# A change to a kernel

A Trainium2 kernel in raw Bass. Each change is traced through the code before it is run; then its result is given, and at the end why.

## The inputs

From the reference program:

~~~python
kernel_name = 'mk_adj_preln_d4_adj_r2_c0e44f'
~~~

The reference program's inputs, by name, type and shape:

~~~text
x: float32 [8, 1024, 128]
adj: float32 [8, 1024, 1024]
L0_gnn_epsilon: float32 []
L0_gnn_W1: float32 [128, 512]
L0_gnn_b1: float32 [512]
L0_gnn_rms_weight: float32 [512]
L0_gnn_W2: float32 [512, 128]
L0_gnn_b2: float32 [128]
L1_gnn_W: float32 [128, 128]
L1_gnn_conv_w: float32 [4]
L1_gnn_conv_b: float32 [1]
L2_gnn_w_se: float32 [3, 128]
L2_gnn_b_se: float32 [3]
L2_gnn_conv1_w: float32 [128, 128, 1]
L2_gnn_bn1_g: float32 [128]
L2_gnn_bn1_b: float32 [128]
L2_gnn_bn1_m: float32 [128]
L2_gnn_bn1_v: float32 [128]
L2_gnn_conv2_w: float32 [128, 128, 17]
L2_gnn_bn2_g: float32 [128]
L2_gnn_bn2_b: float32 [128]
L2_gnn_bn2_m: float32 [128]
L2_gnn_bn2_v: float32 [128]
L2_gnn_w_msg: float32 [128, 128]
L2_gnn_b_msg: float32 [128]
L2_gnn_w_ih: float32 [384, 256]
L2_gnn_b_ih: float32 [384]
L2_gnn_w_hh: float32 [384, 128]
L2_gnn_b_hh: float32 [384]
L3_gnn_W1: float32 [128, 128]
L3_gnn_W2: float32 [128, 128]
L3_gnn_w3: float32 [256, 1]
~~~

## The kernel

This version passes the check below. Parts that the changes do not touch are left out, as marked.

~~~python
from contextlib import ExitStack
import concourse.bass as bass
from concourse import mybir
ALU = mybir.AluOpType
ACT = mybir.ActivationFunctionType
F32 = mybir.dt.float32
F32R = mybir.dt.float32r
BF16 = mybir.dt.bfloat16
P = 128
B, N, D, H = 8, 1024, 128, 512
NB = N // P
HALF = N // 2
HB = NB // 2
HC = H // P
# ... lines 15 to 19 left out
W_MLP1, W_MLP2, W_HOP, W_CONV1, W_CONV2 = 0, HC, 2 * HC, 2 * HC + 1, 2 * HC + 2
# ... lines 21 to 27 left out
COLS = dict(b1=(0, HC), rms=(4, HC), b2=(8, 1), bn1=(9, 4), bn2=(13, 4), bih=(17, 3), bhh=(20, 3),
# ... lines 29 to 33 left out
        self.sem, self.per = ctx.enter_context(nc.semaphore(name)), per
    def at(self, b, n):
        return self.sem, b * self.per + n
def order():
    p = [("p_load",)] + [("p_ln", 0, t) for t in range(3)] + [("p_h0t", t) for t in range(2)]
    for k in range(NB + 1):
        p += [("p_adj", k)] if k < NB else []
        p += [("p_prod0", k - 1)] if k > 0 else []
    p += [("p_deg",)] + [("p_agg", t) for t in range(3)]
    z = [[("p_z", f, c) for c in range(HC)] for f in range(2)]
    rms = [[("p_rms", f, t) for t in range(3)] for f in range(2)]
    silu = [[("p_silu", f, t) for t in range(9)] for f in range(2)]
    p += z[0] + rms[0] + silu[0][:3] + z[1][:2] + silu[0][3:6] + z[1][2:] + silu[0][6:] + rms[1] + silu[1]
# ... lines 47 to 52 stand in the diff
    for f in range(2):
        q += [("q_conv2", f, t) for t in range(len(TAP_PARTS))] + [("q_xc", f, t) for t in range(3)]
# ... lines 55 to 63 stand in the diff
                q += [("q_edge", s // 2 - 1, v) for v in (4, 5)]
# ... lines 65 to 71 stand in the diff
        while n < len(p) and places[n] <= m:
            out.append(p[n])
            n += 1
        out += q[m:m + 1]
    return out
BODY = beside(P_STEPS, Q_STEPS, [round(n * len(Q_STEPS) / len(P_STEPS)) for n in range(len(P_STEPS))]) + P_LAST
def build(nc, x, adj, adj_t, wpack, l3pack, cpack, cols, out):
    ctx = ExitStack()
    with ctx:
        base = (nc.sbuf_base + 63) // 64 * 64
        top = [base]
        def room(nbytes):
# ... lines 84 to 86 left out
        def tile(name, shape, dt, at=None):
            n = 4 if dt in (F32, F32R) else 2
            for s in shape[1:]:
                n *= s
            return nc.alloc_sbuf_tensor_at(name, shape, dt, offset=room(n) if at is None else at)
# ... lines 92 to 106 left out
        row_in = tile("row_in", [P, 2, N], F32)
# ... lines 108 to 110 left out
        at = room(KB4)
        hrow = tile("hrow", [P, N], F32, at)
        th = tile("th", [P, 2, HALF], F32, at)
        at = room(KB4)
        ta = tile("ta", [P, N], F32, at)
        sqt = tile("sqt", [P, HALF], F32, at + 4 * HALF)
        at = room(HC * HALF * 4)
        zb = tile("zb", [P, HC, HALF], F32, at)
# ... lines 119 to 121 left out
        at = room(KB4)
        s_hi = tile("s_hi", [P, 2, HALF], F32R, at)
        s_lo = tile("s_lo", [P, 2, HALF], F32R)
# ... lines 125 to 128 left out
        at = room(2 * KB4)
# ... lines 130 to 134 left out
        at = room(4 * WIDE * 2 + 2 * KB4)
# ... lines 136 to 144 left out
        a_lo = tile("a_lo", [P, 3, HALF], F32R, at3)
# ... lines 146 to 149 left out
        at = room(KB4)
        t1 = tile("t1", [P, N], F32, at)
        urep = tile("urep", [P, N], F32, at)
        at = room(2 * KB4 + 2 * HALF * 4)
        hq = tile("hq", [P, N], F32, at)
        tmp1 = tile("tmp1", [P, N], F32, at)
        tmp2 = tile("tmp2", [P, N], F32, at + KB4)
        a_f = tile("a_f", [P, 3, HALF], F32, at)
        a_hi = tile("a_hi", [P, 3, HALF], F32R, at + 12 * HALF)
        gate = tile("gate", [P, 3, HALF], F32, at)
        pre = tile("pre", [P, 2, N], F32, at)
        ot = tile("ot", [P, HALF], F32, at + 2 * KB4)
        stat = [tile(f"stat{s}", [P, NB, 6], F32) for s in "pq"]
        mv = [tile(f"mv{s}", [P, NB, 2], F32) for s in "pq"]
        ve = [tile(f"ve{s}", [P, NB], F32) for s in "pq"]
        rstd = [tile(f"rstd{s}", [P, NB], F32) for s in "pq"]
        ve4 = tile("ve4", [P, HB], F32)
# ... lines 167 to 173 stand in the diff
        psum3 = tile("psum3", [P, NB], F32)
        rinv = tile("rinv", [P, NB], F32)
        carrier = tile("carrier", [P, 2], F32)
        nc_left = nc.sbuf_usable_end - top[0]
        assert nc_left >= 0, nc_left
        ident, ones = const[:, C_ID, :], const[:, C_ONE, :]
        def psum(name):
            return ctx.enter_context(nc.psum_tensor(name, [P, 2, HALF], F32))
        acc_p, tr_p, acc_q, tr_q = psum("acc_p"), psum("tr_p"), psum("acc_q"), psum("tr_q")
        def flat(t):
            return t[:, :, :].rearrange("p f n -> p (f n)")
        def blocks(t):
# ... lines 186 to 198 left out
        S = {}
        def sig(name, per=1):
            S[name] = Signal(ctx, nc, name, per)
            return S[name]
# ... lines 203 to 206 left out
        row_got = [sig(f"row_got{s}", 16 * NB) for s in range(2)]
        out_sent = sig("out_sent", 16)
        LN = [dict(stats=sig(f"ln{i}_stats"), mean=sig(f"ln{i}_mean"), var=sig(f"ln{i}_var"),
                   rstd=sig(f"ln{i}_rstd"), scaled=sig(f"ln{i}_scaled"), h=sig(f"ln{i}_h")) for i in range(4)]
# ... lines 211 to 216 left out
        z_done = sig("z_done", 2 * HC); zb_ok = sig("zb_ok", 2 * HC); sq_ok = sig("sq_ok", 2 * HC)
        sq_added = sig("sq_added", 2 * (HC - 1))
        ms_done = sig("ms_done", 2); ms_read = sig("ms_read", 2); r4_ok = sig("r4_ok", 2); diag_ok = sig("diag_ok", 2)
        rep_done = sig("rep_done", 2); u_ok = sig("u_ok", 2 * HC); th_ok = sig("th_ok", 2 * HC)
        silu_ok = sig("silu_ok", 2 * HC); s_hi_ok = sig("s_hi_ok", 2 * HC); s_lo_ok = sig("s_lo_ok", 2 * HC)
        w2_done = sig("w2_done", 2 * HC); y0_ok = sig("y0_ok", 2)
        y0_turned = sig("y0_turned"); x1_ok = sig("x1_ok")
        hop_copied = sig("hop_copied", 2 * HOPS); hop_turned = sig("hop_turned", 2 * HOPS)
        hop_scaled = sig("hop_scaled", 2 * HOPS); hop_ok = sig("hop_ok", 2 * HOPS)
        yt_turned = sig("yt_turned"); l1_done = sig("l1_done"); l1_biased = sig("l1_biased"); l1_leaky = sig("l1_leaky")
        rdeg_ok = sig("rdeg_ok"); x2_ok = sig("x2_ok")
        ht_turned = sig("ht_turned", 2); ht32_ok = sig("ht32_ok"); ht_hi_ok = sig("ht_hi_ok", 2); ht_lo_ok = sig("ht_lo_ok", 2)
        s_done = sig("s_done"); s_ok = sig("s_ok"); ss_ok = sig("ss_ok"); ss_hi_ok = sig("ss_hi_ok"); ss_lo_ok = sig("ss_lo_ok")
        rl_done = sig("rl_done"); r32_ok = sig("r32_ok"); l32_ok = sig("l32_ok"); r_hi_ok = sig("r_hi_ok"); l_hi_ok = sig("l_hi_ok")
# ... lines 231 to 237 stand in the diff
        gate_done = sig("gate_done", 2); gate_th = sig("gate_th", 2); gate_r = sig("gate_r", 2); gate_n_in = sig("gate_n_in", 2)
# ... lines 239 to 245 stand in the diff
        block = ctx.enter_context(nc.Block())
        def walk(eng, steps):
            def go(names, bp, bq):
                for name, *args in names:
                    if name in steps:
                        steps[name](bp if name[0] == "p" else bq, *args)
            go(P_STEPS + P_LAST, 0, None)
            with eng.Fori(1, B) as i:
                go(BODY, i, i - 1)
            go(Q_STEPS, None, B - 1)
        @block.sync
        def _(sp):
# ... lines 258 to 264 left out
            def p_adj(b, k):
# ... lines 266 to 268 left out
            def q_ker(b, u):
                if u % 2 == 1 or u >= 2 * NB:
                    return
                m = u // 2
                if m >= 2:
                    sp.wait_ge(*a_m_ok.at(b, 2 * (m - 1)))
                else:
                    sp.wait_ge(*x2_ok.at(b, 1))
                sp.dma_start(row_in[:, m % 2, :], adj_t[b, m * P:(m + 1) * P, :]).then_inc(row_got[m % 2].sem, 16)
            def q_att(b, i, t):
                if t != 0:
                    return
                if i >= 2:
                    sp.wait_ge(*mask_ok.at(b, i - 1))
                else:
                    sp.wait_ge(*a_m_ok.at(b, 2 * (NB - 1 + i)))
                sp.dma_start(row_in[:, i % 2, :], adj[b, i * P:(i + 1) * P, :]).then_inc(row_got[i % 2].sem, 16)
# ... lines 286 to 289 left out
            walk(sp, dict(p_load=p_load, p_adj=p_adj, q_ker=q_ker, q_att=q_att, q_edge=q_edge))
            sp.wait_ge(*out_sent.at(B, 0))
        @block.gpsimd
        def _(pool):
# ... lines 294 to 297 left out
            def ln(b, i, t):
# ... lines 299 to 303 left out
            def p_adj(b, k):
                pool.wait_ge(*adj_got[k % 2].at(b, 16 * (k // 2 + 1)))
                if k == 1:
                    pool.wait_ge(*x2_ok.at(b, 0))
                    pool.tensor_tensor(dacc[:, :], adj_in[:, 0, :], adj_in[:, 1, :], ALU.add).then_inc(deg_added.sem, 2)
                if k > 1:
                    pool.wait_ge(*deg_added.at(b, k))
                    pool.tensor_tensor(dacc[:, :], dacc[:, :], adj_in[:, k % 2, :], ALU.add).then_inc(deg_added.sem, 1)
            def p_z(b, f, c):
                if c > 0:
                    pool.wait_ge(*sq_ok.at(b, HC * f + c + 1))
                    pool.tensor_tensor(sqsum[:, :], sqsum[:, :], sqt[:, :], ALU.add).then_inc(sq_added.sem, 1)
            def p_rms(b, f, t):
# ... lines 317 to 328 stand in the diff
            act.activation(w_hi[:, 0:NW_IN, :], stage_w[:, :, :], ACT.Copy).then_inc(w_hi_ok.sem, 1)
            act.activation(pat[:, :, :], const[:, C_PL:C_PR + 1, :], ACT.Copy).then_inc(set_act.sem, 1)
            def ln(b, i, t):
                h = hrow if i < 2 else hq
                if t == 1:
                    act.wait_ge(*LN[i]["scaled"].at(b, 1))
                    act.activation(h[:, :], h[:, :], ACT.Relu).then_inc(LN[i]["h"].sem, 1)
                    if i != 2:
                        act.wait_ge(*LN[i]["h"].at(b, 1))
                    if i == 0:
                        act.activation(y_hi[:, :], h[:, :], ACT.Copy).then_inc(y_hi_ok.sem, 1)
                    if i == 1:
                        act.activation(y_hi[:, :], h[:, :], ACT.Identity, scale=c_("hop", HOPS)).then_inc(y_hi_ok.sem, 1)
                    if i == 3:
                        act.activation(g_hi[:, :], h[:, :], ACT.Copy).then_inc(h3_hi_ok.sem, 1)
            def p_adj(b, k):
# ... lines 345 to 349 left out
            def p_h0t(b, t):
                if t == 1:
                    act.wait_ge(*h0_turned.at(b, 1))
                    act.activation(ta[:, :], flat(tr_p), ACT.Identity, scale=c_("eps")).then_inc(eh_ok.sem, 1)
# ... lines 354 to 357 left out
            def p_z(b, f, c):
                act.wait_ge(*z_done.at(b, HC * f + c + 1))
# ... lines 360 to 364 left out
                act.activation(zb[:, c, :], tr_p[:, c % 2, :], ACT.Identity, bias=c_("b1", c)).then_inc(zb_ok.sem, 1)
                if c > 1:
                    act.wait_ge(*sq_added.at(b, (HC - 1) * f + c - 1))
                dst = sqsum[:, :] if c == 0 else sqt[:, :]
                act.activation(dst, tr_p[:, c % 2, :], ACT.Square, bias=c_("b1", c)).then_inc(sq_ok.sem, 1)
            def p_silu(b, f, t):
                if t in (0, 4):
                    for c in (t // 2, t // 2 + 1):
                        act.wait_ge(*u_ok.at(b, HC * f + c + 1))
                        if HC * f + c >= 2:
                            act.wait_ge(*s_lo_ok.at(b, HC * f + c - 1))
                        act.activation(th[:, c % 2, :], zb[:, c, :], ACT.Tanh).then_inc(th_ok.sem, 1)
                if t in (2, 6):
                    for c in ((t - 2) // 2, (t - 2) // 2 + 1):
                        act.wait_ge(*silu_ok.at(b, HC * f + c + 1))
                        if HC * f + c >= 2:
                            act.wait_ge(*w2_done.at(b, HC * f + c - 1))
                        act.activation(s_hi[:, c % 2, :], th[:, c % 2, :], ACT.Copy).then_inc(s_hi_ok.sem, 1)
                if t == 8:
                    act.wait_ge(*w2_done.at(b, HC * (f + 1)))
                    act.activation(ta[:, fs(f)], acc_p[:, 1, :], ACT.Identity, bias=c_("b2")).then_inc(y0_ok.sem, 1)
# ... lines 386 to 395 left out
            def p_out(b, t):
                if t == 1:
                    act.wait_ge(*l1_done.at(b, 1))
                    act.activation(tg[:, :], flat(acc_p), ACT.Identity, bias=c_("hop_b")).then_inc(l1_biased.sem, 1)
# ... lines 400 to 405 left out
            def q_s(b, t):
                if t == 1:
                    act.wait_ge(*s_done.at(b, 1))
                    act.activation(tmp1[:, :], flat(acc_q), ACT.Square, bias=c_("bse")).then_inc(ss_ok.sem, 1)
                    act.activation(t1[:, :], flat(acc_q), ACT.Identity, bias=c_("bse")).then_inc(s_ok.sem, 1)
                    act.wait_ge(*ss_ok.at(b, 1))
                    act.activation(ss_hi[:, :], tmp1[:, :], ACT.Copy).then_inc(ss_hi_ok.sem, 1)
                if t == 5:
                    act.wait_ge(*r32_ok.at(b, 1))
                    act.activation(ker_r[:, :], tmp1[:, :], ACT.Copy).then_inc(r_hi_ok.sem, 1)
                    act.wait_ge(*l32_ok.at(b, 1))
                    act.activation(ker_l[:, :], tmp2[:, :], ACT.Copy).then_inc(l_hi_ok.sem, 1)
            def q_msg(b, t):
                if t == 2:
                    act.wait_ge(*msg_b.at(b, 1))
                    act.activation(g_hi[:, :], t1[:, :], ACT.Relu).then_inc(msg_hi_ok.sem, 1)
            def q_ker(b, s):
# ... lines 423 to 429 stand in the diff
                    act.wait_ge(*a_m_ok.at(b, u + 1))
                    if u >= 3:
                        act.wait_ge(*ker_done.at(b, u - 2))
                    act.activation(a_hi[:, u % 3, :], a_f[:, u % 3, :], ACT.Copy).then_inc(a_hi_ok.sem, 1)
            def q_nmp(b, t):
                if t == 0:
                    act.wait_ge(*ker_done.at(b, 2 * NB))
                    act.activation(nmp_hi[:, :], flat(acc_q), ACT.Copy).then_inc(nmp_hi_ok.sem, 1)
            def q_conv1(b, t):
                if t == 1:
                    act.wait_ge(*c1_done.at(b, 1))
                    act.activation(t1[:, :], flat(tr_q), ACT.Relu, bias=x_(X_B1), scale=x_(X_SC1)).then_inc(c1_f_ok.sem, 1)
# ... lines 442 to 449 left out
            def q_gru(b, f, t):
                if t == 1:
                    act.wait_ge(*gate_done.at(b, f + 1))
                    if f == 1:
                        act.wait_ge(*gru_ok.at(b, 1))
                    act.activation(gate[:, 0, :], tr_q[:, 0, :], ACT.Tanh, bias=x_(X_BR), scale=0.5)
                    act.activation(gate[:, 2, :], acc_q[:, 1, :], ACT.Identity, bias=x_(X_BHN), scale=0.5)
                    act.activation(gate[:, 1, :], tr_q[:, 1, :], ACT.Tanh, bias=x_(X_BZ), scale=0.5).then_inc(gate_th.sem, 1)
                if t == 3:
                    act.wait_ge(*gate_n_in.at(b, f + 1))
                    act.activation(gate[:, 2, :], gate[:, 2, :], ACT.Tanh, bias=c_("bih", 2)).then_inc(gate_n.sem, 1)
            def q_rep(b, t):
                if t == 1:
                    act.wait_ge(*rep_s_done.at(b, 1))
                    act.activation(urep[:, :], flat(tr_q), ACT.Copy).then_inc(rep_s_ok.sem, 1)
# ... lines 465 to 473 stand in the diff
            def q_edge(b, q, v):
                if v < 4:
                    n = 4 * q + v
                    act.wait_ge(*p_turned.at(b, n + 1))
                    if n >= 2:
                        act.wait_ge(*edge_done.at(b, n - 1))
                    act.activation(pt_hi[:, n % 2, :], tr_q[:, n % 2, :], ACT.Copy).then_inc(pt_hi_ok.sem, 1)
                if v == 4:
                    act.wait_ge(*edge_done.at(b, 4 * (q + 1)))
                    if q == 3:
                        act.wait_ge(*ot_turned.at(b, 1))
                    act.activation(ot[:, :], acc_q[:, q // 2, :], ACT.Copy).then_inc(ot_ok.sem, 1)
            walk(act, dict(p_ln=ln, p_adj=p_adj, p_h0t=p_h0t, p_agg=p_agg, p_z=p_z, p_silu=p_silu,
                           p_hop=p_hop, p_out=p_out, q_ln=ln, q_ht=q_ht, q_s=q_s,
                           q_msg=q_msg, q_ker=q_ker, q_nmp=q_nmp, q_conv1=q_conv1, q_xc=q_xc, q_gru=q_gru,
                           q_rep=q_rep, q_att=q_att, q_edge=q_edge))
        @block.vector
        def _(dve):
# ... lines 492 to 498 left out
            dve.tensor_scalar(colx[:, X_V:X_V + 1], col[:, bn[1] + 3:bn[1] + 4], BN_EPS, None, ALU.add)
            dve.tensor_scalar(colx[:, X_V + 1:X_V + 2], col[:, bn[2] + 3:bn[2] + 4], BN_EPS, None, ALU.add).then_inc(bn_v.sem, 1)
            dve.wait_ge(bn_r.sem, 1)
            for n, (sc, sh) in {1: (X_SC1, X_B1), 2: (X_SC2, X_B2)}.items():
                g = bn[n]
                then(dve.tensor_tensor(x_(sc), col[:, g:g + 1], colx[:, X_V + 1 + n:X_V + 2 + n], ALU.mult))
                then(dve.tensor_tensor(x_(sh), col[:, g + 2:g + 3], x_(sc), ALU.mult))
                then(dve.tensor_tensor(x_(sh), col[:, g + 1:g + 2], x_(sh), ALU.subtract))
            for g, at in ((0, X_BR), (1, X_BZ)):
                then(dve.tensor_tensor(x_(at), c_("bih", g), c_("bhh", g), ALU.add))
                then(dve.tensor_scalar(x_(at), x_(at), 0.5, None, ALU.mult))
            then(dve.tensor_scalar(x_(X_BHN), c_("bhh", 2), 0.5, None, ALU.mult))
            then(dve.tensor_scalar(colx[:, X_RMS:X_RMS + HC], col[:, COLS["rms"][0]:COLS["rms"][0] + HC], 0.5, None, ALU.mult))
# ... lines 512 to 515 left out
            for n in range(2):
                then(dve.tensor_tensor_reduce(out=stage_v[:, 0, :], in0=stage_l3[:, n, :], in1=stage_l3[:, 2 + n, :],
                                              scale=1.0, scalar=0.0, op0=ALU.mult, op1=ALU.add,
                                              accum_out=colx[:, X_V + n:X_V + n + 1]))
                then(dve.tensor_scalar(stage_v[:, 1, :], ones, x_(X_V + n), None, ALU.mult))
                then(dve.tensor_copy(w_hi[:, NW_IN + n, :], stage_v[:, 1, :]))
                then(dve.tensor_tensor(w_lo[:, NW_IN + n, :], stage_v[:, 1, :], w_hi[:, NW_IN + n, :], ALU.subtract))
            dve.wait_ge(w_hi_ok.sem, 1)
            dve.tensor_tensor(w_lo[:, 0:NW_IN, :], stage_w[:, :, :], w_hi[:, 0:NW_IN, :], ALU.subtract).then_inc(w_ok.sem, 1)
            def ln(b, i, t):
                g, s = i // 2, LN[i]
                src, dst = (xp, hrow) if i < 2 else (xq, hq)
                if t == 0:
# ... lines 529 to 538 left out
                    dve.tensor_scalar(ve[g][:, :], mv[g][:, :, 1], LN_EPS, None, ALU.add).then_inc(s["var"].sem, 1)
                if t == 1:
                    dve.wait_ge(*s["rstd"].at(b, 1))
                    for j in range(NB):
                        last = dve.tensor_scalar(dst[:, ks(j)], src[:, j, :], mv[g][:, j, 0:1], rstd[g][:, j:j + 1],
                                                 ALU.subtract, ALU.mult)
                    last.then_inc(s["scaled"].sem, 1)
                if t == 2 and i == 0:
                    dve.wait_ge(*y_hi_ok.at(b, Y_H0))
                    dve.tensor_tensor(y_lo[:, :], hrow[:, :], y_hi[:, :], ALU.subtract).then_inc(y_lo_ok.sem, 1)
                if t == 2 and i == 1:
                    dve.wait_ge(*y_hi_ok.at(b, Y_W3H))
                    dve.scalar_tensor_tensor(y_lo[:, :], hrow[:, :], c_("hop", HOPS), y_hi[:, :],
                                             ALU.mult, ALU.subtract).then_inc(y_lo_ok.sem, 1)
                if t == 2 and i == 3:
                    dve.wait_ge(*h3_hi_ok.at(b, 1))
                    dve.tensor_tensor(g_lo[:, :], hq[:, :], g_hi[:, :], ALU.subtract).then_inc(h3_lo_ok.sem, 1)
            def p_adj(b, k):
                dve.wait_ge(*adj_hi_ok.at(b, k + 1))
                dve.tensor_tensor(adj_lo[:, k, :], adj_in[:, k % 2, :], adj_hi[:, k, :], ALU.subtract).then_inc(adj_lo_ok.sem, 1)
            def p_deg(b):
                dve.wait_ge(*deg_summed.at(b, 1))
                dve.tensor_scalar(dg[:, 0, :], tr_p[:, 0, 0:NB], 1.0, None, ALU.mult).then_inc(deg_ch.sem, 1)
                dve.wait_ge(*deg_ch.at(b, 1))
                dve.tensor_scalar(dg[:, 1, :], dg[:, 0, :], DEG_EPS, None, ALU.add)
# ... lines 564 to 566 left out
                dve.tensor_tensor(dg[:, 4, :], dg[:, 0, :], dg[:, 3, :], ALU.mult).then_inc(deg_ch.sem, 1)
                dve.wait_ge(*deg_ch.at(b, 3))
                dve.tensor_scalar(dg[:, 3, :], dg[:, 3, :], -1.0, 1.0, ALU.mult, ALU.add).then_inc(deg_ch.sem, 1)
                dve.wait_ge(*deg_ch.at(b, 4))
                dve.tensor_tensor(dg[:, 4, :], dg[:, 4, :], dg[:, 3, :], ALU.add).then_inc(deg_ch.sem, 1)
                dve.wait_ge(*deg_ch.at(b, 5))
                dve.reciprocal(dg[:, 5, :], dg[:, 4, :]).then_inc(deg_ch.sem, 1)
            def p_agg(b, t):
                if t == 0:
                    dve.wait_ge(*eh_ok.at(b, 1))
                    for f in range(2):
                        dve.wait_ge(*prod_done.at(b, f + 1))
                        dve.tensor_tensor(ta[:, fs(f)], acc_p[:, f, :], ta[:, fs(f)], ALU.add).then_inc(agg_ok.sem, 1)
                if t == 2:
                    dve.wait_ge(*y_hi_ok.at(b, Y_AGG))
                    dve.tensor_tensor(y_lo[:, :], ta[:, :], y_hi[:, :], ALU.subtract).then_inc(y_lo_ok.sem, 1)
            def p_rms(b, f, t):
                if t == 0:
                    dve.wait_ge(*ms_done.at(b, f + 1))
                    dve.tensor_scalar(ve4[:, :], tr_p[:, 0, 0:HB], 1.0 / H, RMS_EPS, ALU.mult, ALU.add).then_inc(ms_read.sem, 1)
                if t == 1:
                    dve.wait_ge(*r4_ok.at(b, f + 1))
                    shape = [P, HB, P]
                    dve.tensor_tensor(sqsum[:, :].rearrange("p (j c) -> p j c", c=P), const[:, C_ID:C_ID + 1, :].to_broadcast(shape),
                                      r4[:, :].unsqueeze(2).to_broadcast(shape), ALU.mult).then_inc(diag_ok.sem, 1)
                if t == 2:
                    dve.wait_ge(*rep_done.at(b, f + 1))
                    dve.wait_ge(*zb_ok.at(b, HC * (f + 1)))
                    for c in range(HC):
                        dve.scalar_tensor_tensor(zb[:, c, :], zb[:, c, :], x_(X_RMS + c), acc_p[:, 0, :],
                                                 ALU.mult, ALU.mult).then_inc(u_ok.sem, 1)
            def p_silu(b, f, t):
                if t in (1, 5):
                    for c in ((t - 1) // 2, (t - 1) // 2 + 1):
# ... lines 601 to 610 stand in the diff
                    dve.tensor_tensor(xp[:, :, :], xp[:, :, :], blocks(tr_p), ALU.add).then_inc(x1_ok.sem, 1)
            def p_hop(b, h, t):
                if t == 2:
                    for f in range(2):
                        n = 2 * (h - 1) + f + 1
                        dve.wait_ge(*hop_turned.at(b, n))
                        shape = [P, HB, P]
                        dve.tensor_tensor(tg[:, fs(f)].rearrange("p (j c) -> p j c", c=P),
                                          tr_p[:, f, :].rearrange("p (j c) -> p j c", c=P),
                                          dg[:, 2, f * HB:(f + 1) * HB].unsqueeze(2).to_broadcast(shape), ALU.mult).then_inc(hop_scaled.sem, 1)
                    for f in range(2):
                        n = 2 * (h - 1) + f + 1
                        dve.wait_ge(*hop_scaled.at(b, n))
                        dve.scalar_tensor_tensor(tg[:, fs(f)], hrow[:, fs(f)], c_("hop", HOPS - h), tg[:, fs(f)],
                                                 ALU.mult, ALU.add).then_inc(hop_ok.sem, 1)
                if t == 4 and h < HOPS:
                    dve.wait_ge(*y_hi_ok.at(b, Y_W3H + h))
                    dve.tensor_tensor(y_lo[:, :], tg[:, :], y_hi[:, :], ALU.subtract).then_inc(y_lo_ok.sem, 1)
                if t == 5 and h == HOPS:
                    dve.wait_ge(*y_hi_ok.at(b, Y_T))
                    dve.tensor_tensor(y_lo[:, :], flat(tr_p), y_hi[:, :], ALU.subtract).then_inc(y_lo_ok.sem, 1)
            def p_out(b, t):
                if t == 2:
                    dve.wait_ge(*l1_biased.at(b, 1))
                    dve.scalar_tensor_tensor(tg[:, :], tg[:, :], 0.2, tg[:, :], ALU.mult, ALU.max).then_inc(l1_leaky.sem, 1)
                if t == 3:
                    dve.wait_ge(*deg_ch.at(b, 6))
                    dve.wait_ge(*out_sent.at(b, 0))
                    dve.tensor_copy(rdeg[:, :], dg[:, 5, :]).then_inc(rdeg_ok.sem, 1)
                    dve.wait_ge(*l1_leaky.at(b, 1))
                    dve.tensor_tensor(xq[:, :, :], xp[:, :, :], blocks(tg), ALU.add).then_inc(x2_ok.sem, 1)
            def q_ht(b, n, t):
                if t == 2:
# ... lines 644 to 646 left out
                    dve.tensor_tensor(ht_lo[:, :], ht32[:, :] if n == 0 else flat(tr_q), ht_hi[:, :], ALU.subtract).then_inc(ht_lo_ok.sem, 1)
            def q_s(b, t):
                if t == 2:
                    dve.wait_ge(*ss_hi_ok.at(b, 1))
                    dve.tensor_tensor(ss_lo[:, :], tmp1[:, :], ss_hi[:, :], ALU.subtract).then_inc(ss_lo_ok.sem, 1)
                if t == 4:
                    dve.wait_ge(*rl_done.at(b, 1))
                    dve.wait_ge(*ss_lo_ok.at(b, 1))
                    dve.tensor_tensor(tmp1[:, :], t1[:, :], flat(tr_q), ALU.add).then_inc(r32_ok.sem, 1)
                    dve.scalar_tensor_tensor(tmp2[:, :], t1[:, :], 2.0, flat(acc_q), ALU.mult, ALU.add).then_inc(l32_ok.sem, 1)
                if t == 6:
                    dve.wait_ge(*r_hi_ok.at(b, 1))
                    for a in (32, 96):
                        dve.tensor_tensor(ker_r[a:a + 32, :], tmp1[a:a + 32, :], ker_r[a:a + 32, :], ALU.subtract)
                    dve.wait_ge(*l_hi_ok.at(b, 1))
                    dve.tensor_tensor(ker_l[64:128, :], tmp2[64:128, :], ker_l[64:128, :], ALU.subtract).then_inc(rl_ok.sem, 1)
            def q_msg(b, t):
                if t == 1:
                    dve.wait_ge(*msg_done.at(b, 1))
                    dve.tensor_tensor(blocks(t1), blocks(acc_q), const[:, C_MSG:C_MSG + 1, :].to_broadcast([P, NB, P]),
                                      ALU.add).then_inc(msg_b.sem, 1)
                if t == 3:
                    dve.wait_ge(*msg_hi_ok.at(b, 1))
                    dve.scalar_tensor_tensor(g_lo[:, :], t1[:, :], 0.0, g_hi[:, :], ALU.max, ALU.subtract).then_inc(msg_lo_ok.sem, 1)
            def q_ker(b, s):
                if s < 2 * NB:
                    m = s // 2
                    if s % 2 == 0:
                        dve.wait_ge(*row_got[m % 2].at(b, 16 * (m // 2 + 1)))
# ... lines 676 to 684 stand in the diff
                    dve.tensor_tensor(nmp_lo[:, :], flat(acc_q), nmp_hi[:, :], ALU.subtract).then_inc(nmp_lo_ok.sem, 1)
            def q_conv1(b, t):
                if t == 2:
                    dve.wait_ge(*c1_hi_ok.at(b, 1))
                    dve.tensor_tensor(c1_lo[:, PAD:PAD + N], t1[:, :], c1_hi[:, PAD:PAD + N], ALU.subtract).then_inc(c1_lo_ok.sem, 1)
            def q_xc(b, f, t):
                if t == 0:
                    if f == 0:
                        dve.wait_ge(*c1_lo_ok.at(b, 1))
                    dve.wait_ge(*c2_done.at(b, f + 1))
                    dve.scalar_tensor_tensor(t1[:, fs(f)], acc_q[:, f, :], x_(X_SC2), ht32[:, fs(f)],
                                             ALU.mult, ALU.add).then_inc(xc_sum.sem, 1)
                if t == 2:
                    dve.wait_ge(*xc_hi_ok.at(b, f + 1))
                    dve.tensor_tensor(g_lo[:, fs(f)], t1[:, fs(f)], g_hi[:, fs(f)], ALU.subtract).then_inc(xc_lo_ok.sem, 1)
            def q_gru(b, f, t):
                if t == 2:
                    dve.wait_ge(*gate_th.at(b, f + 1))
                    dve.scalar_tensor_tensor(gate[:, 2, :], gate[:, 0, :], 1.0, gate[:, 2, :], ALU.add, ALU.mult).then_inc(gate_r.sem, 1)
                    dve.wait_ge(*gate_r.at(b, f + 1))
                    dve.tensor_tensor(gate[:, 2, :], acc_q[:, 0, :], gate[:, 2, :], ALU.add).then_inc(gate_n_in.sem, 1)
                if t == 4:
                    dve.wait_ge(*gate_d.at(b, f + 1))
                    dve.scalar_tensor_tensor(gate[:, 1, :], gate[:, 1, :], 1.0, gate[:, 0, :], ALU.add, ALU.mult).then_inc(gate_zd.sem, 1)
                    dve.wait_ge(*gate_zd.at(b, f + 1))
                    dve.scalar_tensor_tensor(t1[:, fs(f)], gate[:, 1, :], 0.5, gate[:, 2, :], ALU.mult, ALU.add).then_inc(gru_ok.sem, 1)
            def q_x3(b, t):
                if t == 1:
                    dve.wait_ge(*gru_turned.at(b, 1))
# ... lines 714 to 742 stand in the diff
                                             scalar=-3e38, op0=ALU.add, op1=ALU.max, accum_out=amax[:, i:i + 1]).then_inc(att_ok.sem, 1)
                    dve.wait_ge(*att_ok.at(b, i + 1))
                    dve.tensor_scalar(nmax[:, i:i + 1], amax[:, i:i + 1], -1.0, None, ALU.mult).then_inc(nmax_ok.sem, 1)
            def q_edge(b, q, v):
                f = q // 2
                if v < 4:
                    n = 4 * q + v
                    dve.wait_ge(*pt_hi_ok.at(b, n + 1))
                    dve.tensor_tensor(pt_lo[:, n % 2, :], tr_q[:, n % 2, :], pt_hi[:, n % 2, :], ALU.subtract).then_inc(pt_lo_ok.sem, 1)
                if v == 4:
                    dve.wait_ge(*prow_ok.at(b, HB * (f + 1)))
                    dve.reciprocal(rinv[:, f * HB:(f + 1) * HB], psum3[:, f * HB:(f + 1) * HB]).then_inc(rinv_ok.sem, 1)
                if v == 5:
                    dve.wait_ge(*rinv_ok.at(b, f + 1))
                    dve.wait_ge(*ot_turned.at(b, f + 1))
                    for j in range(HB):
                        n = f * HB + j
                        last = dve.scalar_tensor_tensor(xq[:, n, :], tr_q[:, 0, ks(j)], rinv[:, n:n + 1], xq[:, n, :], ALU.mult, ALU.add)
                    last.then_inc(out_ok.sem, 1)
            walk(dve, dict(p_ln=ln, p_adj=p_adj, p_deg=p_deg, p_agg=p_agg, p_rms=p_rms, p_silu=p_silu, p_x1=p_x1,
                           p_hop=p_hop, p_out=p_out, q_ln=ln, q_ht=q_ht, q_s=q_s, q_msg=q_msg,
                           q_ker=q_ker, q_nmp=q_nmp, q_conv1=q_conv1, q_xc=q_xc, q_gru=q_gru, q_x3=q_x3,
                           q_att=q_att, q_edge=q_edge))
        @block.tensor
        def _(pe):
# ... lines 768 to 801 left out
            def p_prod(b, h, f):
                if f == 0:
                    pe.wait_ge(*y_lo_ok.at(b, Y_W3H + h - 1))
                if h == 1:
                    pe.wait_ge(*(u_ok.at(b, 2 * HC) if f == 0 else y0_ok.at(b, 2)))
# ... lines 807 to 812 left out
            def p_z(b, f, c):
# ... lines 814 to 818 left out
                if HC * f + c >= 2:
                    pe.wait_ge(*sq_ok.at(b, HC * f + c - 1))
                weight(tr_p[:, c % 2, :], W_MLP1 + c, y_hi[:, fs(f)], y_lo[:, fs(f)]).then_inc(z_done.sem, 1)
            def p_rms(b, f, t):
                if t == 0:
                    pe.wait_ge(*sq_added.at(b, (HC - 1) * (f + 1)))
# ... lines 825 to 827 left out
                if t == 1:
                    pe.wait_ge(*diag_ok.at(b, f + 1))
                    pe.wait_ge(*(agg_ok.at(b, 2) if f == 0 else u_ok.at(b, HC)))
                    pe.matmul(acc_p[:, 0, :], ones, sqsum[:, :], start=True, stop=True).then_inc(rep_done.sem, 1)
            def p_silu(b, f, t):
                if t in (3, 7):
                    for c in ((t - 3) // 2, (t - 3) // 2 + 1):
                        if f == 1 and c == 0:
                            pe.wait_ge(*y0_ok.at(b, 1))
                        pe.wait_ge(*s_lo_ok.at(b, HC * f + c + 1))
                        weight(acc_p[:, 1, :], W_MLP2 + c, s_hi[:, c % 2, :], s_lo[:, c % 2, :], c == 0, c == HC - 1).then_inc(w2_done.sem, 1)
# ... lines 839 to 855 left out
            def p_out(b, t):
# ... lines 857 to 884 left out
            def q_msg(b, t):
                if t == 0:
                    pe.wait_ge(*l32_ok.at(b, 1))
                    for j in range(NB):
                        last = three(acc_q[:, j // HB, ks(j % HB)], ht_hi[:, ks(j)], ht_lo[:, ks(j)],
                                     w_hi[:, W_MSG, :], w_lo[:, W_MSG, :], True, True)
                    last.then_inc(msg_done.sem, 1)
            def q_ker(b, s):
                if s < 2 * NB:
                    if s == 0:
                        pe.wait_ge(*rl_ok.at(b, 1))
                    if s >= 2:
                        pe.wait_ge(*a_f_ok.at(b, s - 1))
                    pe.matmul(tr_q[:, s % 2, :], ker_l[:, ks(s // 2)], ker_r[:, fs(s % 2)], start=True, stop=True).then_inc(dist_done.sem, 1)
                u = s - 2
                if u >= 0:
# ... lines 901 to 907 stand in the diff
                if t == 0:
                    pe.wait_ge(*a_f_ok.at(b, 2 * NB))
                    for f in range(2):
                        last = weight(tr_q[:, f, :], W_CONV1, ht_hi[:, fs(f)], ht_lo[:, fs(f)])
                    last.then_inc(c1_done.sem, 1)
            def q_conv2(b, f, part):
                if f == 0 and part == 0:
                    pe.wait_ge(*c1_lo_ok.at(b, 1))
                    pe.wait_ge(*nmp_lo_ok.at(b, 1))
                for t in TAP_PARTS[part]:
                    at = f * HALF + t
# ... lines 919 to 921 left out
            def q_gru(b, f, t):
# ... lines 923 to 950 left out
            def q_edge(b, q, v):
# ... lines 952 to 959 left out
                if v == 0:
                    pe.wait_ge(*prow_ok.at(b, 2 * (q + 1)))
                    if q == 0:
                        pe.wait_ge(*rep_s_ok.at(b, 2))
# ... lines 964 to 984 left out
            walk(pe, dict(p_h0t=p_h0t, p_prod0=p_prod0, p_deg=p_deg, p_prod=p_prod, p_z=p_z, p_rms=p_rms, p_silu=p_silu,
                          p_x1=p_x1, p_hop=p_hop, p_out=p_out, q_ht=q_ht, q_s=q_s, q_msg=q_msg, q_ker=q_ker,
                          q_conv1=q_conv1, q_conv2=q_conv2, q_gru=q_gru, q_x3=q_x3, q_rep=q_rep, q_edge=q_edge))
def kernel(**inputs):
# ... lines 989 to 993 left out
    mats = [a["L0_gnn_W1"][:, c * P:(c + 1) * P] for c in range(HC)]
    mats += [a["L0_gnn_W2"][c * P:(c + 1) * P, :] for c in range(HC)]
# ... lines 996 to 1020 left out
    columns = [a["L0_gnn_b1"].reshape(HC, P), a["L0_gnn_rms_weight"].reshape(HC, P), a["L0_gnn_b2"][None]]
# ... lines 1022 to 1027 left out
    arrays = dict(x=a["x"], adj=a["adj"], adj_t=a["adj"].transpose(0, 2, 1), wpack=wpack, l3pack=l3pack,
# ... lines 1029 to 1036 left out
~~~

## The check

Each version is built for the chip and then run in the instruction-level simulator with its race detector on. The run must end, and the outputs must be finite and agree with the reference within bounds. A version can fail by a data race, a semaphore race, a deadlock, NaN or inf, wrong values, a read of memory that it has not written, or a refusal by the build. The simulator fills memory that was never written with NaN and refuses most reads of bytes that still belong to an earlier tile.

## Change 1, to the kernel above

~~~diff
--- before.py
+++ after.py
@@ -47,6 +47,7 @@
     p += [("p_x1", t) for t in range(2)] + [("p_ln", 1, t) for t in range(3)]
     for h in range(1, HOPS + 1):
         p += [("p_prod", h, 0), ("p_hop", h, 0), ("p_prod", h, 1)] + [("p_hop", h, t) for t in range(1, 6)]
+    p += [("p_out", t) for t in range(3)]
     q = [("q_ln", 2, t) for t in range(2)] + [("q_ht", 0, t) for t in range(3)] + [("q_s", t) for t in range(7)]
     q += [("q_msg", t) for t in range(4)] + [("q_ker", u) for u in range(2 * NB + 2)]
     q += [("q_nmp", t) for t in range(2)] + [("q_conv1", t) for t in range(3)]
@@ -55,9 +56,9 @@
     q += [("q_gru", f, t) for f in range(2) for t in range(5)] + [("q_x3", t) for t in range(2)]
     q += [("q_ln", 3, t) for t in range(3)] + [("q_ht", 1, t) for t in range(3)] + [("q_rep", t) for t in range(2)]
     for s in range(NB + 2):
-        for t in (2, 1, 0):
-            if 0 <= s - t < NB:
-                q.append(("q_att", s - t, t))
+        for t, back in ((3, 2), (1, 1), (2, 1), (0, 0)):
+            if 0 <= s - back < NB:
+                q.append(("q_att", s - back, t))
         if s >= 3 and s % 2 == 1:
             q += [("q_edge", s // 2 - 1, v) for v in range(4)]
             if s % 4 == 1:
@@ -65,7 +66,7 @@
     return p, q
 TAP_PARTS = [range(0, 3), range(3, 6), range(6, 9), range(9, 12), range(12, 15), range(15, TAPS)]
 P_STEPS, Q_STEPS = order()
-P_LAST = [("p_out", t) for t in range(4)]
+P_LAST = [("p_out", 3)]
 def beside(p, q, places):
     out, n = [], 0
     for m in range(len(q) + 1):
@@ -167,7 +168,6 @@
         r4 = tile("r4", [P, HB], F32)
         dg = tile("dg", [P, 6, NB], F32)
         rdeg = tile("rdeg", [P, NB], F32)
-        s2raw = tile("s2raw", [P, NB], F32)
         s2 = tile("s2", [P, NB], F32)
         amax = tile("amax", [P, NB], F32)
         nmax = tile("nmax", [P, NB], F32)
@@ -231,7 +231,7 @@
         rl_ok = sig("rl_ok")
         msg_done = sig("msg_done"); msg_b = sig("msg_b"); msg_hi_ok = sig("msg_hi_ok"); msg_lo_ok = sig("msg_lo_ok")
         dist_done = sig("dist_done", 2 * NB); a_f_ok = sig("a_f_ok", 2 * NB); a_m_ok = sig("a_m_ok", 2 * NB); a_hi_ok = sig("a_hi_ok", 2 * NB)
-        a_lo_ok = sig("a_lo_ok", 2 * NB); ker_done = sig("ker_done", 2 * NB)
+        a_lo_ok = [sig(f"a_lo_ok{s}", NB) for s in range(2)]; ker_done = sig("ker_done", 2 * NB)
         nmp_hi_ok = sig("nmp_hi_ok"); nmp_lo_ok = sig("nmp_lo_ok")
         c1_done = sig("c1_done"); c1_f_ok = sig("c1_f_ok"); c1_hi_ok = sig("c1_hi_ok"); c1_lo_ok = sig("c1_lo_ok")
         c2_done = sig("c2_done", 2); xc_sum = sig("xc_sum", 2); xc_ok = sig("xc_ok", 2); xc_hi_ok = sig("xc_hi_ok", 2); xc_lo_ok = sig("xc_lo_ok", 2)
@@ -239,7 +239,7 @@
         gate_n = sig("gate_n", 2); gate_d = sig("gate_d", 2); gate_zd = sig("gate_zd", 2); gru_ok = sig("gru_ok", 2)
         gru_turned = sig("gru_turned"); x3_ok = sig("x3_ok"); h3_hi_ok = sig("h3_hi_ok"); h3_lo_ok = sig("h3_lo_ok")
         rep_s_done = sig("rep_s_done"); rep_s_ok = sig("rep_s_ok", 2)
-        s2_raw_ok = sig("s2_raw_ok", NB); s2_ok = sig("s2_ok", NB); pre_ok = sig("pre_ok", NB); leaky_ok = sig("leaky_ok", NB)
+        s2_prod_ok = sig("s2_prod_ok", NB); s2_ok = sig("s2_ok", NB); pre_ok = sig("pre_ok", NB); leaky_ok = sig("leaky_ok", NB)
         alpha_ok = sig("alpha_ok", NB); mask_ok = sig("mask_ok", NB); att_ok = sig("att_ok", NB); nmax_ok = sig("nmax_ok", NB); prow_ok = sig("prow_ok", NB)
         p_turned = sig("p_turned", 2 * NB); pt_hi_ok = sig("pt_hi_ok", 2 * NB); pt_lo_ok = sig("pt_lo_ok", 2 * NB); edge_done = sig("edge_done", 2 * NB)
         ot_ok = sig("ot_ok", 2); ot_turned = sig("ot_turned", 2); rinv_ok = sig("rinv_ok", 2); out_ok = sig("out_ok", 2)
@@ -317,12 +317,33 @@
                 if t == 0:
                     pool.wait_ge(*ms_read.at(b, f + 1))
                     pool.tensor_tensor(r4[:, :], ve4[:, :], halves[:, 0:HB], ALU.pow).then_inc(r4_ok.sem, 1)
+            def p_silu(b, f, t):
+                if t in (3, 7):
+                    for c in ((t - 3) // 2, (t - 3) // 2 + 1):
+                        pool.wait_ge(*s_hi_ok.at(b, HC * f + c + 1))
+                        pool.tensor_tensor(s_lo[:, c % 2, :], th[:, c % 2, :], s_hi[:, c % 2, :], ALU.subtract).then_inc(s_lo_ok.sem, 1)
+            def q_ker(b, s):
+                u = s - 1
+                if 0 < u < 2 * NB and u % 2 == 1:
+                    pool.wait_ge(*a_hi_ok.at(b, u + 1))
+                    pool.tensor_tensor(a_lo[:, u % 3, :], a_f[:, u % 3, :], a_hi[:, u % 3, :], ALU.subtract).then_inc(a_lo_ok[1].sem, 1)
+            def q_att(b, i, t):
+                if t != 0:
+                    return
+                s = i % 2
+                pool.wait_ge(*row_got[s].at(b, 16 * (NB // 2 + i // 2 + 1)))
+                if i == 0:
+                    pool.wait_ge(*rep_s_ok.at(b, 1))
+                if i >= 2:
+                    pool.wait_ge(*prow_ok.at(b, i - 1))
+                pool.tensor_tensor(pre[:, s, :], row_in[:, s, :], urep[:, :], ALU.mult).then_inc(s2_prod_ok.sem, 1)
             def q_gru(b, f, t):
                 if t != 3:
                     return
                 pool.wait_ge(*gate_n.at(b, f + 1))
                 pool.tensor_tensor(gate[:, 0, :], ht32[:, fs(f)], gate[:, 2, :], ALU.subtract).then_inc(gate_d.sem, 1)
-            walk(pool, dict(p_ln=ln, q_ln=ln, p_adj=p_adj, p_z=p_z, p_rms=p_rms, q_gru=q_gru))
+            walk(pool, dict(p_ln=ln, q_ln=ln, p_adj=p_adj, p_z=p_z, p_rms=p_rms, p_silu=p_silu,
+                            q_ker=q_ker, q_gru=q_gru, q_att=q_att))
         @block.scalar
         def _(act):
             act.wait_ge(setup_in.sem, 64)
@@ -423,7 +444,7 @@
                 if s < 2 * NB:
                     act.wait_ge(*dist_done.at(b, s + 1))
                     if s >= 3:
-                        act.wait_ge(*a_lo_ok.at(b, s - 2))
+                        act.wait_ge(*a_lo_ok[(s - 3) % 2].at(b, (s - 3) // 2 + 1))
                     act.activation(a_f[:, s % 3, :], tr_q[:, s % 2, :], ACT.Exp).then_inc(a_f_ok.sem, 1)
                 u = s - 1
                 if 0 <= u < 2 * NB:
@@ -465,9 +486,15 @@
                     act.activation(s1rep[:, :], flat(acc_q), ACT.Copy).then_inc(rep_s_ok.sem, 1)
             def q_att(b, i, t):
                 if t == 1:
+                    act.wait_ge(*s2_prod_ok.at(b, i + 1))
+                    if i == 0:
+                        act.wait_ge(*rdeg_ok.at(b, 1))
+                    act.activation(pre[:, i % 2, :], pre[:, i % 2, :], ACT.Identity, scale=rdeg[:, i:i + 1],
+                                   accum_out=s2[:, i:i + 1]).then_inc(s2_ok.sem, 1)
+                if t == 2:
                     act.wait_ge(*leaky_ok.at(b, i + 1))
                     act.activation(pre[:, i % 2, :], pre[:, i % 2, :], ACT.Exp).then_inc(alpha_ok.sem, 1)
-                if t == 2:
+                if t == 3:
                     act.wait_ge(*nmax_ok.at(b, i + 1))
                     act.activation(prow[i % 4][:, :], pre[:, i % 2, :], ACT.Exp, bias=nmax[:, i:i + 1],
                                    accum_out=psum3[:, i:i + 1]).then_inc(prow_ok.sem, 1)
@@ -601,10 +628,6 @@
                         dve.wait_ge(*th_ok.at(b, HC * f + c + 1))
                         dve.scalar_tensor_tensor(th[:, c % 2, :], th[:, c % 2, :], 1.0, zb[:, c, :],
                                                  ALU.add, ALU.mult).then_inc(silu_ok.sem, 1)
-                if t in (3, 7):
-                    for c in ((t - 3) // 2, (t - 3) // 2 + 1):
-                        dve.wait_ge(*s_hi_ok.at(b, HC * f + c + 1))
-                        dve.tensor_tensor(s_lo[:, c % 2, :], th[:, c % 2, :], s_hi[:, c % 2, :], ALU.subtract).then_inc(s_lo_ok.sem, 1)
             def p_x1(b, t):
                 if t == 1:
                     dve.wait_ge(*y0_turned.at(b, 1))
@@ -676,9 +699,9 @@
                     dve.wait_ge(*a_f_ok.at(b, s + 1))
                     dve.tensor_tensor(a_f[:, s % 3, :], a_f[:, s % 3, :], row_in[:, m % 2, fs(s % 2)], ALU.mult).then_inc(a_m_ok.sem, 1)
                 u = s - 1
-                if 0 <= u < 2 * NB:
+                if 0 <= u < 2 * NB and u % 2 == 0:
                     dve.wait_ge(*a_hi_ok.at(b, u + 1))
-                    dve.tensor_tensor(a_lo[:, u % 3, :], a_f[:, u % 3, :], a_hi[:, u % 3, :], ALU.subtract).then_inc(a_lo_ok.sem, 1)
+                    dve.tensor_tensor(a_lo[:, u % 3, :], a_f[:, u % 3, :], a_hi[:, u % 3, :], ALU.subtract).then_inc(a_lo_ok[0].sem, 1)
             def q_nmp(b, t):
                 if t == 1:
                     dve.wait_ge(*nmp_hi_ok.at(b, 1))
@@ -714,29 +737,20 @@
                     dve.tensor_tensor(xq[:, :, :], xq[:, :, :], blocks(tr_q), ALU.add).then_inc(x3_ok.sem, 1)
             def q_att(b, i, t):
                 s = i % 2
-                if t == 0:
-                    dve.wait_ge(*row_got[s].at(b, 16 * (NB // 2 + i // 2 + 1)))
-                    if i == 0:
-                        dve.wait_ge(*rep_s_ok.at(b, 2))
-                        dve.wait_ge(*rdeg_ok.at(b, 1))
-                    if i >= 2:
-                        dve.wait_ge(*prow_ok.at(b, i - 1))
-                    dve.tensor_tensor_reduce(out=pre[:, s, :], in0=row_in[:, s, :], in1=urep[:, :], scale=1.0, scalar=0.0,
-                                             op0=ALU.mult, op1=ALU.add, accum_out=s2raw[:, i:i + 1]).then_inc(s2_raw_ok.sem, 1)
-                    dve.wait_ge(*s2_raw_ok.at(b, i + 1))
-                    dve.tensor_tensor(s2[:, i:i + 1], s2raw[:, i:i + 1], rdeg[:, i:i + 1], ALU.mult).then_inc(s2_ok.sem, 1)
-                if t == 1:
+                if t == 2:
                     if i >= 4:
                         dve.wait_ge(*p_turned.at(b, 4 * (i // 2 - 1)))
                     elif i == 0:
                         dve.wait_ge(*gate_done.at(b, 2))
                     dve.tensor_scalar(prow[i % 4][:, :], row_in[:, s, :], 0.0, NEG_INF, ALU.is_le, ALU.mult)
                     dve.wait_ge(*s2_ok.at(b, i + 1))
+                    if i == 0:
+                        dve.wait_ge(*rep_s_ok.at(b, 2))
                     dve.scalar_tensor_tensor(pre[:, s, :], s1rep[:, :], s2[:, i:i + 1], row_in[:, s, :],
                                              ALU.add, ALU.mult).then_inc(mask_ok.sem, 1)
                     dve.wait_ge(*mask_ok.at(b, i + 1))
                     dve.scalar_tensor_tensor(pre[:, s, :], pre[:, s, :], 0.2, pre[:, s, :], ALU.mult, ALU.max).then_inc(leaky_ok.sem, 1)
-                if t == 2:
+                if t == 3:
                     dve.wait_ge(*alpha_ok.at(b, i + 1))
                     dve.memset(carrier[:, 1:2], 0.0)
                     dve.tensor_tensor_reduce(out=pre[:, s, :], in0=pre[:, s, :], in1=prow[i % 4][:, :], scale=1.0,
@@ -901,7 +915,7 @@
                     m, f = u // 2, u % 2
                     if u == 0:
                         pe.wait_ge(*msg_lo_ok.at(b, 1))
-                    pe.wait_ge(*a_lo_ok.at(b, u + 1))
+                    pe.wait_ge(*a_lo_ok[u % 2].at(b, u // 2 + 1))
                     three(acc_q[:, f, :], g_hi[:, ks(m)], g_lo[:, ks(m)], a_hi[:, u % 3, :], a_lo[:, u % 3, :],
                           m == 0, m == NB - 1).then_inc(ker_done.sem, 1)
             def q_conv1(b, t):
~~~

### Trace

1. The hunks, in order.
   - `order()`: `p_out` 0..2 move into P_STEPS, and P_LAST keeps `p_out` 3.
   - Attention order: per s it is now (s-2,3), (s-1,1), (s-1,2), (s,0).
   - Tile `s2raw` [P, 8] is dropped.
   - `a_lo_ok` becomes two signals of NB increments each. `s2_raw_ok` becomes `s2_prod_ok`.
   - Pool gains `p_silu` (s_lo), `q_ker` (odd a_lo) and `q_att` (product row_in * urep into pre).
   - ACT `q_ker` re-indexes a_lo_ok. ACT `q_att` gains t=1, a scale by rdeg accumulating into s2, and its old steps become t=2 and t=3.
   - DVE loses the s_lo block, the odd a_lo and the whole t=0 attention block. Its old t=1 and t=2 become t=2 and t=3.
   - PE re-indexes its a_lo_ok wait.

2. Does moving `p_out` 0..2 break an order? `xq` and `rdeg` are written only at t=3, which stays after every Q step of batch b-1. Steps t=1 and t=2 touch `tg` and `acc_p`, which `p_hop` and `p_prod` already use beside Q. PE's `p_out` body is left out, so nothing is claimed for it. The printed waits (`l1_done`, `l1_biased`) point to earlier steps.

3. s_lo on Pool. Pool waits `s_hi_ok.at(b, HC * f + c + 1)`.
   - For f=0, c=2, ACT waited `w2_done` 1 before that s_hi, so PE has finished with s_lo slot 0.
   - For n=0 of the next batch, ACT had waited `w2_done.at(b, HC * (f + 1))` at t=8, which covers the last reads.
   - `th` is rewritten only after ACT waits `s_lo_ok.at(b, HC * f + c - 1)`: count 1 for n=2, count 6 for n=7.
   - `hrow` shares bytes with `th`. DVE rewrites it in LN 1 only after `y0_turned`, which follows y0_ok, w2_done and s_lo_ok. That chain orders Pool's reads of `th` before the rewrite.
   - All operands are in SBUF, so Pool's lack of a PSUM port does not matter. The Trainium skill does not say how Pool rounds a float32r result.

4. a_lo split. The 16 blocks give 8 even ones on DVE and 8 odd ones on Pool, matching per=NB.
   - ACT at s=3 waits signal 0 at count 1 (block 0). At s=4 it waits signal 1 at 1 (block 1). At s=15 it waits signal 0 at 7 (block 12).
   - PE at u=1 waits signal 1 at 1, and at u=15 signal 1 at 8.
   - Pool runs u=1 at s=2 and u=15 at s=16, and range(18) reaches both.
   - Could Pool overwrite a slot that PE still reads? `a_hi_ok` u+1 follows ACT's `ker_done.at(b, u - 2)`, which is block u-3, the same slot.
   - At u=1 Pool inherits DVE's history through a_hi_ok 2 and a_m_ok 2. What else lives at `at3` is left out.
   - Each wait names an earlier step or the same one, so no cycle appears.

5. Pool's attention product. It waits `row_got[s]` at 16*(4+i//2+1): 80 for i=0 and 1, 96 for i=2, 128 for i=7.
   - Is urep ready? `rep_s_ok.at(b, 1)` is raised by the urep copy, the first of ACT's two increments.
   - Is pre[s] free? For i=2, `prow_ok` 1 says that row 0's final exp has read it. For i=0, the former `hq` bytes were last used to make g_lo and by PE's `q_ht` transposes, both upstream of the rep matmuls.

6. ACT t=1. It waits `s2_prod_ok` i+1 and, at i=0, `rdeg_ok` 1. It then scales pre in place and accumulates into s2[:, i]. The scale is a [P, 1] operand and the accumulator output is one that ScalarE offers, so the form is ordinary. The next rdeg write in `p_out` 3 follows DVE's `s2_ok` 8 wait. Dropping s2raw is harmless: s2 now receives the sum of product times rdeg directly.

7. Waits removed with DVE's old t=0: `row_got[s]`, `rep_s_ok` 2, `rdeg_ok`, `prow_ok` i-1, and `s2_raw_ok` i+1, which stood between the block's two instructions.
   - `rep_s_ok` 2 returns before s1rep is read.
   - `rdeg_ok` moved to ACT.
   - `prow_ok` moved to Pool.
   - `row_got` moved to Pool only. Does DVE still read row_in ahead of any wait that implies it?

8. DVE t=2 begins with an optional wait and then
   `dve.tensor_scalar(prow[i % 4][:, :], row_in[:, s, :], 0.0, NEG_INF, ALU.is_le, ALU.mult)`.
   Only afterwards comes `dve.wait_ge(*s2_ok.at(b, i + 1))`, the wait that carries Pool's row_got through s2_prod_ok and ACT. So the mask read comes before it. The waits ahead of that read, per row:
   - i=0: `gate_done` 2, a PE signal from the GRU, unrelated to the attention row.
   - i=1, 2, 3: none of its own.
   - i=4 and above: `p_turned` 4*(i//2-1), that is 4 for i=4 and 8 for i=6, which covers earlier prow rows only.

9. Could an earlier DVE step supply the order? Take i=2, whose DVE step (2,2) comes at s=3.
   - DVE runs (1,3) first, which waits `alpha_ok` 2.
   - ACT raises that at (1,2), before its own (2,1) step where it waits `s2_prod_ok` 3. It therefore carries only rows 0 and 1.
   - SP starts row 2's DMA into row_in slot 0 after `mask_ok` 1, which DVE raised at (0,2). Within the Q steps alone, DVE's last row_got[0] knowledge is 80, from row 0, while row 2 needs 96.
   - Row 0 has the same gap: DVE's last direct wait on row_got[0] is 64, from `q_ker` m=6, and row 0 needs 80.
   - Issuing the DMA early proves nothing. The Trainium skill's DMA page says that the full completion increment is what shows that the data landed.
   So the DMA write of row_in and the DVE mask read have no order between them for any i.

10. Other direction on row_in: SP's wait on `mask_ok` i-1 follows both DVE's mask and score reads and Pool's product read, so overwriting the slot is ordered. prow[i % 4] keeps its old p_turned and gate_done guards. The old block had row_got ahead of the mask read at an earlier step; no line now replaces that wait on DVE.

11. Ranking. The unordered pair is the row DMA into row_in and DVE's mask `tensor_scalar`. It appears first at i=0 of the first Q batch and recurs at every row. It is a missing edge on every schedule, even where timing would deliver the bytes. Wrong masks could follow if the read came early, but the race detector should report the pair first. No deadlock, bad count or illegal operand was found in the printed lines. The forecast is a data race on row_in.

Verdict before the run: it fails with a data race (chance of passing: 4 in 100).

### Result

The version failed with a data race.

~~~text
RaceCondition: Single-core race (core 0)
READ(row_in_62) without proper synchronization with prior op WRITE(row_in_62) that updates row_got0 to 80, but this READ only waited on row_got0 >= 64. The prior op is SDMA packets on HWDGE queue of SP (qSPDynamicHW) engines 0,1,2,3,4,5,6,7,8,9,10,11,12,13,14,15 (#30 on engine 0).
Prior Instruction I-307 :  SP DMACopy wait:S[a_m_ok]>=R[SP_tmp_304] out=[dt.float32@row_in_62_set:[[2048, 128], [1, 1024]], R64[SP_bcreg0_lo:SP_bcreg0_hi]] in=[dt.float32@in_adj_set:R[SP_tmp_209][[1024, 128], [1, 1024]], R64[SP_bcreg0_lo:SP_bcreg0_hi]] queue=qSPDynamicHW mode=Copy oob_is_err=True cce_op=AluOpType.bypass single_packet=False ant_dge_precooked=True  update:S[row_got0]+=16
Current Instruction I-2164 : DVE TensorScalarPtr wait:S[gate_done]>=R[DVE_tmp_2081] out=[dt.float32@prow0_92_set:[[1024, 128], [1, 1024]]] in=[dt.float32@row_in_62_set:[[2048, 128], [1, 1024]], 0, -9000000000000000] op0=AluOpType.is_le reverse0=False op1=AluOpType.mult reverse1=False apply_transpose=False is_tensor_scalar_addr=False is_scalar_tensor_tensor=False is_tensor_tensor_scan=False negate_second_output=False 
~~~

## Trying a fix

Steps 8 and 9 found it: I-2164 is DVE's mask `tensor_scalar` at i=0, holding row_got0 64; I-307 is SP's row DMA raising it to 80. DVE needs its own row_got wait before that read, at every row; Pool's stays.

~~~diff
--- before.py
+++ after.py
@@ -743,4 +743,5 @@
                     elif i == 0:
                         dve.wait_ge(*gate_done.at(b, 2))
+                    dve.wait_ge(*row_got[s].at(b, 16 * (NB // 2 + i // 2 + 1)))
                     dve.tensor_scalar(prow[i % 4][:, :], row_in[:, s, :], 0.0, NEG_INF, ALU.is_le, ALU.mult)
                     dve.wait_ge(*s2_ok.at(b, i + 1))
~~~

The wait asks for 80 at rows 0 and 1 up to 128 at rows 6 and 7, Pool's counts, so each mask read follows its DMA. The next increment of the same signal follows `mask_ok` of that row, hence this wait; no cycle arises. The main risk is a hidden fault: `prow` is now written before `rep_s_ok` 2, and its byte neighbours are left out. Pool's float32r rounding is a smaller risk. Chance of passing: 86 in 100.

The patched version passed the check.

The run confirms that the restored wait removes the reported race and that nothing else fails the check; the patched version was not run on a chip. The patch cures the fault and keeps the whole change. Moving the `s2_ok` wait above the mask read would also serve, but would order the mask after Pool's product and ACT's scaling, which it does not need. The forecast's "follows `mask_ok` of that row" is false for rows 6 and 7: SP's next DMAs wait for `x2_ok` of the next batch. DVE raises that after this wait, so the conclusion stands.

## Why change 1 failed

The Trainium skill's DMA page gives the deciding rule: only the full semaphore increment says that all data landed. Before the change, t=0 ran the wait earlier on the same DVE queue.

A chip could be harmed too: if row 0's DMA is late, the mask is computed from bytes of `adj_t` row block 6 still in slot 0. How often that timing occurs was not measured; for row 0, SP's own wait before the DMA is for `a_m_ok` 14.

The trace in hindsight. The trace's forecast was right, and steps 7 to 9 decided it: the moved wait, the read ahead of `s2_ok`, and the last direct wait on the row's DMA.

Step 3's rule for `th` is too wide: ACT's `s_lo_ok` wait stands under `if HC * f + c >= 2`, so n=0 and n=1 skip it, and ACT's `w2_done` wait at t=8 of the batch before covers them. Step 2's "written only at t=3" holds of `xq` within `p_out`; `q_x3` and `q_edge` write it too.

Step 9's "for any i" and step 11's "recurs at every row" go beyond the evidence: the message names row 0, and P steps interleaved in `BODY` were not followed for other rows. The same holds of "at every row" in the try: the pass does not show that each row needs the wait. Step 2 left PE's `p_out` unjudged and step 4 the rest of `at3`, both on left-out lines. Step 3's link from `y0_ok` to `y0_turned` also rests on PE lines that are left out. The pass of the patched version settles, in the simulator only, the Pool moves and the `p_out` move.

To carry over. When an operation and its DMA wait move to another engine, check every other use of that buffer left on the old engine, and whether it stands before the first wait that carries the DMA's completion back.
